# A change to a kernel

A Trainium2 kernel in raw Bass. Each change is traced through the code before it is run; then its result is given, and at the end why.

## The kernel

This version passes the check below.

~~~python
from contextlib import ExitStack
import concourse.bass as bass
from concourse import mybir
NF = 27
P = 128
ONE_HOT = (11, 12, 14, 15, 18, 19, 24, 25)
def dlrm_tower(nc, dense_ctx, ids, tables, w_top1, b_top1, w_top2, b_top2, w_top3, out):
    fp32 = mybir.dt.float32
    fp32r = mybir.dt.float32r
    fp16 = mybir.dt.float16
    u32 = mybir.dt.uint32
    ACT = mybir.ActivationFunctionType
    ALU = mybir.AluOpType
    B, ND = dense_ctx.shape
    D = tables[0].shape[1]
    H1, H2 = w_top1.shape[1], w_top2.shape[1]
    CH = B // P
    PAD = 32
    NS = P // PAD
    NG = P // NS
    STEP = 8
    NSTEP = NG // STEP
    QF = 4
    GATHERED = [f for f in range(NF) if f not in ONE_HOT]
    BATCHES = [GATHERED[i:i + QF] for i in range(0, len(GATHERED), QF)]
    NB = len(BATCHES)
    NT = len(ONE_HOT)
    V = tables[ONE_HOT[0]].shape[0]
    KT = 8
    VP = V // KT
    VP16 = VP // 16 * 16
    RING = 8
    EARLY = NB
    NK = (NF - 1) // 2
    PITCH = NF + NK
    KC = 3
    NR = NF // KC
    NP = NR * NK
    SPARE = P - NP
    DENSE = [range(0, SPARE), range(SPARE, ND), range(ND, ND)]
    KROWS = [NP + len(r) for r in DENSE]
    O1, O2 = H1 // P, H2 // P
    def runs(features):
        found = []
        for i, f in enumerate(features):
            if found and f == found[-1][1] + found[-1][2]:
                found[-1][2] += 1
            else:
                found.append([i, f, 1])
        return found
    def pair_row(n, m):
        return n * NF - n * (n + 1) // 2 + (m - n - 1)
    def w1_pieces():
        for n in range(NF - 1):
            count = min(NK, NF - 1 - n)
            yield pair_row(n, n + 1), count, n // NR, NK * (n % NR), 1
        for m in range(NK):
            for c in range(KC):
                lo, hi = max(m + NF - NK, c * NR), min(NF, (c + 1) * NR)
                if lo < hi:
                    k = m + NF - 1 - lo
                    yield pair_row(m, lo), hi - lo, c, NK * (lo - c * NR) + k, NK - 1
        for c, r in enumerate(DENSE):
            if len(r):
                yield NF * (NF - 1) // 2 + r.start, len(r), c, NP, 1
    W1_PIECES = list(w1_pieces())
    ctx = ExitStack()
    with ctx:
        def sb(name, shape, dt=fp32):
            return ctx.enter_context(nc.sbuf_tensor(name, shape, dt))
        def ps(name, shape):
            return ctx.enter_context(nc.psum_tensor(name, shape, fp32))
        def sem(name):
            return ctx.enter_context(nc.semaphore(name))
        ids_sb = sb("ids_sb", [P, CH, NF], u32)
        rows = [sb(f"rows{i}", [P, len(GATHERED), D]) for i in range(2)]
        rows_t = sb("rows_t", [D, CH, NG, NS, PAD])
        table = [sb(f"table{i}", [VP, KT, D]) for i in range(3)]
        table_hi = [sb(f"table_hi{i}", [VP, KT, D], fp32r) for i in range(3)]
        table_lo = [sb(f"table_lo{i}", [VP, KT, D], fp32r) for i in range(2)]
        one_hot = sb("one_hot", [VP, RING, B], fp32r)
        id_less_row = sb("id_less_row", [VP, NT, B], fp16)
        ids_f = sb("ids_f", [P, CH, NT])
        ids_t = sb("ids_t", [NT, B], fp16)
        pick = sb("pick", [NT, NT], fp16)
        first_row = sb("first_row", [P, 1])
        dots = sb("dots", [P, NF, NG])
        sym = sb("sym", [P, PAD, PITCH])
        pairs = sb("pairs", [P, NF, NK])
        z_t = sb("z_t", [P, CH, KC, P])
        h1 = sb("h1", [P, O1, P])
        h2 = sb("h2", [P, O2, P])
        y_sb = sb("y_sb", [P, CH])
        w1_sb = sb("w1_sb", [P, KC, H1])
        w2_sb = sb("w2_sb", [P, O1, H2])
        w3_sb = sb("w3_sb", [P, O2])
        b1_sb = sb("b1_sb", [P, O1])
        b2_sb = sb("b2_sb", [P, O2])
        dense_sb = sb("dense_sb", [P, CH, ND])
        dense_t = sb("dense_t", [ND, CH, P])
        ident = sb("ident", [P, P])
        ps_t = [ps(f"ps_t{i}", [P, QF, P]) for i in range(2)]
        ps_g = [ps(f"ps_g{i}", [P, STEP, P]) for i in range(2)]
        ps_rows = [ps_g[0][:, 0:4, :], ps_g[0][:, 4:8, :]]
        ps_ids = [ps_g[1][:, 0:4, :], ps_g[1][:, 4:8, :]]
        ps_act = ps("ps_act", [P, 4, P])
        ps_dve = ps("ps_dve", [P, 4, P])
        def mlp_banks(c):
            return (ps_act, ps_dve) if c < CH - 1 else (ps_g[0][:, 0:4, :], ps_g[0][:, 4:8, :])
        def ps_z(c):
            first, second = mlp_banks(c)
            return first[0:NP, 0:1, :], second[0:NP, 0:KC - 1, :]
        def ps_h(c, k, outputs):
            return mlp_banks(c)[k // (outputs // 2)][:, k % (outputs // 2), :]
        def ps_y(c):
            return mlp_banks(c)[0][:, 3, 0:1]
        Z_CHUNKS = [range(0, 1), range(1, KC)]
        Z_AT = NB - 2
        pads = rows_t[:, :, :, :, NF:PAD].rearrange("d c g s f -> d c (g s) f")
        sym_pairs = sym[:].rearrange("p n m -> p (n m)")[:, 1:1 + NF * (PITCH + 1)].rearrange(
            "p (n k) -> p n k", k=PITCH + 1)[:, :, 0:NK]
        ids_loaded = sem("ids_loaded")
        gathered = [[sem(f"gathered{i}_{q}") for q in range(NB)] for i in range(2)]
        dense_loaded = sem("dense_loaded")
        w1_loaded = sem("w1_loaded")
        w23_loaded = sem("w23_loaded")
        biases_loaded = sem("biases_loaded")
        ident_cleared = sem("ident_cleared")
        ident_ready = sem("ident_ready")
        pads_ready = sem("pads_ready")
        dense_transposed = sem("dense_transposed")
        dense_copied = sem("dense_copied")
        dense_placed = sem("dense_placed")
        rows_transposed = sem("rows_transposed")
        ids_converted = sem("ids_converted")
        ids_transposed = sem("ids_transposed")
        ids_t_ready = sem("ids_t_ready")
        pick_ready = sem("pick_ready")
        first_row_ready = sem("first_row_ready")
        ids_spread = sem("ids_spread")
        id_less_row_ready = sem("id_less_row_ready")
        table_loaded = [sem(f"table_loaded{i}") for i in range(3)]
        hi_ready = sem("hi_ready")
        lo_ready = sem("lo_ready")
        one_hot_ready = sem("one_hot_ready")
        one_hot_used = sem("one_hot_used")
        looked_up_copied = sem("looked_up_copied")
        products_done = sem("products_done")
        dots_by_dve = sem("dots_by_dve")
        dots_by_act = sem("dots_by_act")
        sym_blocks = sem("sym_blocks")
        pairs_ready = sem("pairs_ready")
        columns_repeated = sem("columns_repeated")
        z_transposed = sem("z_transposed")
        z_first = sem("z_first")
        z_rest = sem("z_rest")
        rows_t_copied = sem("rows_t_copied")
        layer1_done = sem("layer1_done")
        h1_first = sem("h1_first")
        h1_second = sem("h1_second")
        layer2_done = sem("layer2_done")
        h2_by_act = sem("h2_by_act")
        h2_by_dve = sem("h2_by_dve")
        layer3_done = sem("layer3_done")
        y_copied = sem("y_copied")
        out_stored = sem("out_stored")
        block = ctx.enter_context(nc.Block())
        @block.sync
        def _(sp):
            sp.dma_start(ids_sb[:], ids.rearrange("(p c) f -> p c f", c=CH)).then_inc(ids_loaded, 16)
            pieces = list(W1_PIECES)
            def load_w1(count):
                for row, count, c, p0, step in [pieces.pop(0) for _ in range(min(count, len(pieces)))]:
                    sp.dma_start(w1_sb[p0:p0 + step * (count - 1) + 1:step, c, :],
                                 w_top1[row:row + count, :]).then_inc(w1_loaded, 16)
            for t, f in enumerate(ONE_HOT):
                if t >= 3:
                    sp.wait_ge(lo_ready, t - 2)
                rows_of = tables[f].rearrange("(p k) d -> p k d", k=KT)
                sp.dma_start(table[t % 3][0:VP16], rows_of[0:VP16]).then_inc(table_loaded[t % 3], 16)
                sp.dma_start(table[t % 3][VP16:VP], rows_of[VP16:VP]).then_inc(table_loaded[t % 3], 16)
                if t == 1:
                    sp.dma_start(dense_sb[:], dense_ctx.rearrange("(p c) f -> p c f", c=CH)).then_inc(dense_loaded, 16)
                if t >= 2:
                    load_w1(6)
            load_w1(len(pieces))
            sp.dma_start(w2_sb[:], w_top2.rearrange("(p k) n -> p k n", k=O1)).then_inc(w23_loaded, 16)
            sp.dma_start(w3_sb[:], w_top3.rearrange("(p k) o -> p (k o)", k=O2)).then_inc(w23_loaded, 16)
            sp.dma_start(b1_sb[:], b_top1.rearrange("(p k) -> p k", k=O1)).then_inc(biases_loaded, 16)
            sp.dma_start(b2_sb[:], b_top2.rearrange("(p k) -> p k", k=O2)).then_inc(biases_loaded, 16)
            sp.wait_ge(dense_copied, 1)
            for k, r in enumerate(DENSE):
                if len(r):
                    sp.dma_start(z_t[NP:NP + len(r), :, k, :],
                                 dense_t[r.start:r.stop, :, :]).then_inc(dense_placed, 16)
            sp.wait_ge(y_copied, CH)
            sp.dma_start(out.rearrange("(p c) o -> p (c o)", c=CH), y_sb[:]).then_inc(out_stored, 16)
            sp.wait_ge(out_stored, 16)
        @block.gpsimd
        def _(pool):
            nc.gpsimd.memset(ident[:], 0.0).then_inc(ident_cleared, 1)
            pool.wait_ge(ident_cleared, 1)
            nc.gpsimd.affine_select(out=ident[:], in_=ident[:], compare_op=ALU.not_equal, fill=1.0, base=0,
                                    pattern=[[-1, P]], channel_multiplier=1).then_inc(ident_ready, 1)
            nc.gpsimd.iota(first_row[:], pattern=[[0, 1]], base=0, channel_multiplier=-KT,
                           allow_small_or_imprecise_dtypes=True).then_inc(first_row_ready, 1)
            nc.gpsimd.memset(pads[:, CH // 2:CH], 0.0).then_inc(pads_ready, 1)
            pool.wait_ge(ids_loaded, 16)
            for c in range(CH):
                for q, fs in enumerate(BATCHES):
                    if c >= 2:
                        pool.wait_ge(rows_transposed, NB * (c - 2) + q + 1)
                    for i, f in enumerate(fs):
                        nc.gpsimd.indirect_dma_start(
                            out=rows[c % 2][:, QF * q + i, :], out_offset=None, in_=tables[f],
                            in_offset=bass.IndirectOffsetOnAxis(ap=ids_sb[:, c, f:f + 1], axis=0),
                        ).then_inc(gathered[c % 2][q], 16)
        def copy_dots(copy, c, j, s):
            q = slice(PAD * s, PAD * (s + 1))
            return copy(dots[q, :, STEP * j:STEP * (j + 1)].rearrange("n m g -> n g m"),
                        ps_g[(NSTEP * c + j) % 2][q, :, NF * s:NF * (s + 1)])
        def repeat_columns(copy):
            return copy(sym[:, NF - NK:NF, NF:PITCH], sym[:, NF - NK:NF, 0:NK])
        @block.scalar
        def _(act):
            copy = nc.scalar.copy
            def copy_z(c):
                act.wait_ge(z_transposed, 2 * c + 1)
                copy(z_t[0:NP, c, 0:1, :], ps_z(c)[0]).then_inc(z_first, 1)
            def relu1(c):
                if c == 0:
                    act.wait_ge(biases_loaded, 32)
                act.wait_ge(layer1_done, 2 * c + 1)
                for k in range(0, O1 // 2):
                    last = nc.scalar.activation(h1[:, k, :], ps_h(c, k, O1), ACT.Relu, bias=b1_sb[:, k:k + 1])
                last.then_inc(h1_first, 1)
            def relu2(c):
                act.wait_ge(layer2_done, 2 * c + 1)
                for k in range(0, O2 // 2):
                    last = nc.scalar.activation(h2[:, k, :], ps_h(c, k, O2), ACT.Relu, bias=b2_sb[:, k:k + 1])
                last.then_inc(h2_by_act, 1)
            def copy_y(c):
                act.wait_ge(layer3_done, c + 1)
                copy(y_sb[:, c:c + 1], ps_y(c)).then_inc(y_copied, 1)
            def split_hi(t):
                act.wait_ge(table_loaded[t % 3], 32 * (t // 3 + 1))
                if t >= 3:
                    act.wait_ge(one_hot_used, KT * (t - 2))
                copy(table_hi[t % 3][:], table[t % 3][:]).then_inc(hi_ready, 1)
            def subtract_first_row(t):
                act.wait_ge(ids_spread, t + 1)
                nc.scalar.activation(id_less_row[:, t, :], ps_ids[t % 2][0:VP].rearrange("p c b -> p (c b)"),
                                     ACT.Identity, bias=first_row[0:VP, 0:1]).then_inc(id_less_row_ready, 1)
            def copy_looked_up(t):
                act.wait_ge(one_hot_used, KT * (t + 1))
                copy(rows_t[:, :, :, :, ONE_HOT[t]].rearrange("d c g s -> d c s g"),
                     ps_rows[t % 2].rearrange("d c (s g) -> d c s g", s=NS)).then_inc(looked_up_copied, 1)
            def copy_rows_t(b):
                c, q = divmod(b, NB)
                act.wait_ge(rows_transposed, b + 1)
                for i, f, n in runs(BATCHES[q]):
                    last = copy(rows_t[:, c, :, :, f:f + n].rearrange("d g s f -> d f s g"),
                                ps_t[b % 2][:, i:i + n, :].rearrange("d f (s g) -> d f s g", s=NS))
                last.then_inc(rows_t_copied, 1)
            act.wait_ge(ids_transposed, 1)
            copy(ids_t[:], ps_t[0][0:NT, :, :].rearrange("t c p -> t (c p)")).then_inc(ids_t_ready, 1)
            act.wait_ge(first_row_ready, 1)
            split_hi(0)
            subtract_first_row(0)
            subtract_first_row(1)
            split_hi(1)
            for t in range(NT):
                if t + 2 < NT:
                    subtract_first_row(t + 2)
                    split_hi(t + 2)
                copy_looked_up(t)
                if 1 <= t <= EARLY:
                    copy_rows_t(t - 1)
            for c in range(CH):
                for q in range(NB):
                    if q == Z_AT and c > 0:
                        copy_z(c - 1)
                    if q == NB - 1 and c > 0:
                        relu1(c - 1)
                    if NB * c + q >= EARLY:
                        copy_rows_t(NB * c + q)
                    if q == 1 and c > 1:
                        copy_y(c - 2)
                if c > 0:
                    act.wait_ge(sym_blocks, c)
                for j in range(NSTEP):
                    act.wait_ge(products_done, NSTEP * c + j + 1)
                    for s in range(0, NS // 2):
                        last = copy_dots(copy, c, j, s)
                    last.then_inc(dots_by_act, 1)
                if c == CH - 1:
                    act.wait_ge(sym_blocks, c + 1)
                    repeat_columns(copy).then_inc(columns_repeated, 1)
                if c > 0:
                    relu2(c - 1)
            copy_z(CH - 1)
            copy_y(CH - 2)
            relu1(CH - 1)
            relu2(CH - 1)
            copy_y(CH - 1)
        @block.vector
        def _(dve):
            copy = nc.vector.tensor_copy
            def copy_z(c):
                dve.wait_ge(z_transposed, 2 * c + 2)
                copy(z_t[0:NP, c, 1:KC, :], ps_z(c)[1]).then_inc(z_rest, 1)
            def relu1(c):
                if c == 0:
                    dve.wait_ge(biases_loaded, 32)
                dve.wait_ge(layer1_done, 2 * c + 2)
                for k in range(O1 // 2, O1):
                    last = nc.vector.tensor_scalar(h1[:, k, :], ps_h(c, k, O1), b1_sb[:, k:k + 1], 0.0,
                                                   ALU.add, ALU.max)
                last.then_inc(h1_second, 1)
            def relu2(c):
                dve.wait_ge(layer2_done, 2 * c + 2)
                for k in range(O2 // 2, O2):
                    last = nc.vector.tensor_scalar(h2[:, k, :], ps_h(c, k, O2), b2_sb[:, k:k + 1], 0.0,
                                                   ALU.add, ALU.max)
                last.then_inc(h2_by_dve, 1)
            nc.vector.memset(pads[:, 0:CH // 2], 0.0).then_inc(pads_ready, 1)
            dve.wait_ge(ident_ready, 1)
            copy(pick[:], ident[0:NT, 0:NT]).then_inc(pick_ready, 1)
            dve.wait_ge(ids_loaded, 16)
            for i, f, n in runs(ONE_HOT):
                last = copy(ids_f[:, :, i:i + n], ids_sb[:, :, f:f + n])
            last.then_inc(ids_converted, 1)
            for t in range(NT):
                dve.wait_ge(hi_ready, t + 1)
                dve.wait_ge(table_loaded[t % 3], 32 * (t // 3 + 1))
                if t >= 2:
                    dve.wait_ge(one_hot_used, KT * (t - 1))
                nc.vector.tensor_tensor(table_lo[t % 2][:], table[t % 3][:], table_hi[t % 3][:].bitcast(fp32),
                                        ALU.subtract).then_inc(lo_ready, 1)
                dve.wait_ge(id_less_row_ready, t + 1)
                for k in range(KT):
                    i = KT * t + k
                    if i >= RING:
                        dve.wait_ge(one_hot_used, i - RING + 1)
                    nc.vector.tensor_scalar(one_hot[:, i % RING, :], id_less_row[:, t, :], float(k), None,
                                            ALU.is_equal).then_inc(one_hot_ready, 1)
                if t == 1:
                    dve.wait_ge(dense_transposed, 1)
                    copy(dense_t[:], ps_dve[0:ND, :, :]).then_inc(dense_copied, 1)
            for c in range(CH):
                if c > 0:
                    copy_z(c - 1)
                    relu1(c - 1)
                for j in range(NSTEP):
                    dve.wait_ge(products_done, NSTEP * c + j + 1)
                    for s in range(NS // 2, NS):
                        last = copy_dots(copy, c, j, s)
                    last.then_inc(dots_by_dve, 1)
                dve.wait_ge(dots_by_dve, NSTEP * (c + 1))
                dve.wait_ge(dots_by_act, NSTEP * (c + 1))
                nc.vector.transpose(sym[:].rearrange("p n m -> p m n")[:, 0:NF, :], dots[:]).then_inc(sym_blocks, 1)
                dve.wait_ge(sym_blocks, c + 1)
                if c > 0:
                    dve.wait_ge(z_transposed, 2 * c)
                if c < CH - 1:
                    repeat_columns(copy).then_inc(columns_repeated, 1)
                copy(pairs[:, 0:NF - NK, :], sym_pairs[:, 0:NF - NK, :])
                dve.wait_ge(columns_repeated, c + 1)
                copy(pairs[:, NF - NK:NF, :], sym_pairs[:, NF - NK:NF, :]).then_inc(pairs_ready, 1)
                if c > 0:
                    relu2(c - 1)
            copy_z(CH - 1)
            relu1(CH - 1)
            relu2(CH - 1)
        @block.tensor
        def _(pe):
            def spread_ids(t):
                if t >= 2:
                    pe.wait_ge(id_less_row_ready, t - 1)
                nc.tensor.matmul(ps_ids[t % 2].rearrange("p c b -> p (c b)"), pick[:, t:t + 1].to_broadcast([NT, P]), ids_t[:],
                                 start=True, stop=True).then_inc(ids_spread, 1)
            def look_up(t):
                pe.wait_ge(hi_ready, t + 1)
                pe.wait_ge(lo_ready, t + 1)
                if t >= 2:
                    pe.wait_ge(looked_up_copied, t - 1)
                bank = ps_rows[t % 2].rearrange("d c b -> d (c b)")
                for k in range(KT):
                    i = KT * t + k
                    pe.wait_ge(one_hot_ready, i + 1)
                    nc.tensor.matmul(bank, table_hi[t % 3][:, k, :], one_hot[:, i % RING, :],
                                     start=(k == 0), stop=False)
                    last = nc.tensor.matmul(bank, table_lo[t % 2][:, k, :], one_hot[:, i % RING, :],
                                            start=False, stop=(k == KT - 1))
                    last.then_inc(one_hot_used, 1)
            def transpose_rows(b):
                c, q = divmod(b, NB)
                pe.wait_ge(gathered[c % 2][q], 16 * len(BATCHES[q]) * (c // 2 + 1))
                if b >= 2:
                    pe.wait_ge(rows_t_copied, b - 1)
                for i in range(len(BATCHES[q])):
                    last = nc.tensor.transpose(ps_t[b % 2][:, i, :], rows[c % 2][:, QF * q + i, :], ident[:])
                last.then_inc(rows_transposed, 1)
            def multiply_rows(c):
                pe.wait_ge(rows_t_copied, NB * (c + 1))
                if c == 0:
                    pe.wait_ge(looked_up_copied, NT)
                    pe.wait_ge(pads_ready, 2)
                for j in range(NSTEP):
                    t = NSTEP * c + j
                    if t >= 2:
                        pe.wait_ge(dots_by_act, t - 1)
                        pe.wait_ge(dots_by_dve, t - 1)
                    for i in range(STEP):
                        g = STEP * j + i
                        last = nc.tensor.matmul(ps_g[t % 2][:, i, 0:NS * NF],
                                                rows_t[:, c, g, :, :].rearrange("d s f -> d (s f)"),
                                                rows_t[:, c, g, :, 0:NF], start=True, stop=True)
                    last.then_inc(products_done, 1)
            def transpose_pairs(c):
                pe.wait_ge(pairs_ready, c + 1)
                if 0 < c < CH - 1:
                    pe.wait_ge(y_copied, c)
                for bank, ks in zip(ps_z(c), Z_CHUNKS):
                    for j, k in enumerate(ks):
                        last = nc.tensor.transpose(bank[:, j, :],
                                                   pairs[:, NR * k:NR * (k + 1), :].rearrange("p n k -> p (n k)"),
                                                   ident[:])
                    last.then_inc(z_transposed, 1)
            def layer1(c, half):
                if half == 0:
                    if c == 0:
                        pe.wait_ge(dense_copied, 1)
                        pe.wait_ge(dense_placed, 32)
                        pe.wait_ge(w1_loaded, 16 * len(W1_PIECES))
                for o in range(O1 // 2 * half, O1 // 2 * (half + 1)):
                    for k in range(KC):
                        if o == 0 and k == 0:
                            pe.wait_ge(z_first, c + 1)
                        if o == 0 and k == 1:
                            pe.wait_ge(z_rest, c + 1)
                        K = KROWS[k]
                        last = nc.tensor.matmul(ps_h(c, o, O1), w1_sb[0:K, k, o:H1:O1], z_t[0:K, c, k, :],
                                                start=(k == 0), stop=(k == KC - 1))
                last.then_inc(layer1_done, 1)
            def layer2(c):
                if c == 0:
                    pe.wait_ge(w23_loaded, 32)
                pe.wait_ge(h1_first, c + 1)
                for o in range(O2):
                    for k in range(O1):
                        if (o, k) == (0, O1 // 2):
                            pe.wait_ge(h1_second, c + 1)
                        last = nc.tensor.matmul(ps_h(c, o, O2), w2_sb[:, k, o:H2:O2], h1[:, k, :],
                                                start=(k == 0), stop=(k == O1 - 1))
                    last.then_inc(layer2_done, 1)
            def layer3(c):
                for k in range(O2):
                    pe.wait_ge(h2_by_dve if k else h2_by_act, c + 1)
                    last = nc.tensor.matmul(ps_y(c), h2[:, k, :], w3_sb[:, k:k + 1],
                                            start=(k == 0), stop=(k == O2 - 1))
                last.then_inc(layer3_done, 1)
            pe.wait_ge(ident_ready, 1)
            pe.wait_ge(ids_converted, 1)
            for c in range(CH):
                last = nc.tensor.transpose(ps_t[0][0:NT, c, :], ids_f[:, c, :], ident[:])
            last.then_inc(ids_transposed, 1)
            pe.wait_ge(ids_t_ready, 1)
            pe.wait_ge(pick_ready, 1)
            spread_ids(0)
            spread_ids(1)
            pe.wait_ge(dense_loaded, 16)
            for c in range(CH):
                last = nc.tensor.transpose(ps_dve[0:ND, c, :], dense_sb[:, c, :], ident[:])
            last.then_inc(dense_transposed, 1)
            for t in range(NT):
                look_up(t)
                if t + 2 < NT:
                    spread_ids(t + 2)
                if 1 <= t <= EARLY:
                    transpose_rows(t - 1)
            for c in range(CH):
                for q in range(NB):
                    if q == Z_AT and c > 0:
                        transpose_pairs(c - 1)
                    if q == NB - 1 and c > 0:
                        layer1(c - 1, 0)
                    if NB * c + q >= EARLY:
                        transpose_rows(NB * c + q)
                    if q == 1 and c > 1:
                        layer3(c - 2)
                if c > 0:
                    layer1(c - 1, 1)
                multiply_rows(c)
                if c > 0:
                    layer2(c - 1)
            transpose_pairs(CH - 1)
            layer3(CH - 2)
            layer1(CH - 1, 0)
            layer1(CH - 1, 1)
            layer2(CH - 1)
            layer3(CH - 1)
def kernel(**inputs):
    import numpy as np
    import concourse.bacc as bacc
    from concourse.bass_utils import run_bass_kernel_spmd
    nc = bacc.Bacc("TRN2", target_bir_lowering=False, num_devices=1)
    arrays, aps = {}, {}
    for name, value in inputs.items():
        a = np.ascontiguousarray(value)
        arrays[f"in_{name}"] = a.view(np.uint32) if name == "ids" else a
        aps[name] = nc.dram_tensor(f"in_{name}", a.shape, mybir.dt.from_np(arrays[f"in_{name}"].dtype),
                                   kind="ExternalInput").ap()
    out = nc.dram_tensor("out", (inputs["dense_ctx"].shape[0], 1), mybir.dt.float32, kind="ExternalOutput").ap()
    dlrm_tower(nc, aps["dense_ctx"], aps["ids"], [aps[f"tbl_{f}"] for f in range(NF)],
               aps["W_top1"], aps["b_top1"], aps["W_top2"], aps["b_top2"], aps["W_top3"], out)
    return run_bass_kernel_spmd(nc, [arrays], core_ids=[0]).results[0]["out"]
~~~

## The check

Each version is built for the chip and then run in the instruction-level simulator with its race detector on. The run must end, and the outputs must be finite and agree with the reference within bounds. A version can fail by a data race, a semaphore race, a deadlock, NaN or inf, wrong values, a read of memory that it has not written, or a refusal by the build. The simulator fills memory that was never written with NaN and refuses most reads of bytes that still belong to an earlier tile. The race detector takes semaphore waits and drains, with what follows from them, as order. Queue order serves between TensorE's matmuls and transposes, except in the row-tile case below; on another engine it does not order a compute instruction's write after an earlier compute instruction's read, whatever the distance. It also counts as data races, when nothing orders them, two engines on one PSUM bank and 32-partition quadrant, reads included; two matmuls from different row tiles of one tiling mode into one bank and quadrant; and two Pool instructions in which different Q7 cores both read or both write the same 16 partitions, the cores being counted from each operand's start partition. A wait on an engine's compute instruction covers its earlier compute instructions. Most reads of SBUF or PSUM bytes last written under another tensor's name are refused, padding included.

## Change 1, to the kernel above

~~~diff
--- before.py
+++ after.py
@@ -3,7 +3,8 @@
 from concourse import mybir
 NF = 27
 P = 128
-ONE_HOT = (11, 12, 14, 15, 18, 19, 24, 25)
+ONE_HOT = (11, 12, 14, 15, 18, 19, 24, 25, 10)
+FIRST_CHUNK = {10: 2}
 def dlrm_tower(nc, dense_ctx, ids, tables, w_top1, b_top1, w_top2, b_top2, w_top3, out):
     fp32 = mybir.dt.float32
     fp32r = mybir.dt.float32r
@@ -18,19 +19,22 @@
     PAD = 32
     NS = P // PAD
     NG = P // NS
+    LIVE = P - PAD + NF
     STEP = 8
     NSTEP = NG // STEP
     QF = 4
-    GATHERED = [f for f in range(NF) if f not in ONE_HOT]
-    BATCHES = [GATHERED[i:i + QF] for i in range(0, len(GATHERED), QF)]
-    NB = len(BATCHES)
     NT = len(ONE_HOT)
+    FROM = [FIRST_CHUNK.get(f, 0) for f in ONE_HOT]
+    GATHERED = [[f for f in range(NF) if f not in ONE_HOT or c < FIRST_CHUNK.get(f, 0)] for c in range(CH)]
+    BATCHES = [[fs[i:i + QF] for i in range(0, len(fs), QF)] for fs in GATHERED]
+    NB = len(BATCHES[0])
     V = tables[ONE_HOT[0]].shape[0]
     KT = 8
     VP = V // KT
     VP16 = VP // 16 * 16
+    WARM = (4, 2, 2)
     RING = 8
-    EARLY = NB
+    EARLY = 2 * NB
     NK = (NF - 1) // 2
     PITCH = NF + NK
     KC = 3
@@ -73,7 +77,7 @@
         def sem(name):
             return ctx.enter_context(nc.semaphore(name))
         ids_sb = sb("ids_sb", [P, CH, NF], u32)
-        rows = [sb(f"rows{i}", [P, len(GATHERED), D]) for i in range(2)]
+        rows = [sb(f"rows{i}", [P, len(GATHERED[0]), D]) for i in range(2)]
         rows_t = sb("rows_t", [D, CH, NG, NS, PAD])
         table = [sb(f"table{i}", [VP, KT, D]) for i in range(3)]
         table_hi = [sb(f"table_hi{i}", [VP, KT, D], fp32r) for i in range(3)]
@@ -88,8 +92,8 @@
         sym = sb("sym", [P, PAD, PITCH])
         pairs = sb("pairs", [P, NF, NK])
         z_t = sb("z_t", [P, CH, KC, P])
-        h1 = sb("h1", [P, O1, P])
-        h2 = sb("h2", [P, O2, P])
+        h1 = sb("h1", [P, 2, O1, P])
+        h2 = sb("h2", [P, 2, O2, P])
         y_sb = sb("y_sb", [P, CH])
         w1_sb = sb("w1_sb", [P, KC, H1])
         w2_sb = sb("w2_sb", [P, O1, H2])
@@ -99,6 +103,7 @@
         dense_sb = sb("dense_sb", [P, CH, ND])
         dense_t = sb("dense_t", [ND, CH, P])
         ident = sb("ident", [P, P])
+        nothing = sb("nothing", [P, 512], mybir.dt.bfloat16)
         ps_t = [ps(f"ps_t{i}", [P, QF, P]) for i in range(2)]
         ps_g = [ps(f"ps_g{i}", [P, STEP, P]) for i in range(2)]
         ps_rows = [ps_g[0][:, 0:4, :], ps_g[0][:, 4:8, :]]
@@ -127,7 +132,9 @@
         biases_loaded = sem("biases_loaded")
         ident_cleared = sem("ident_cleared")
         ident_ready = sem("ident_ready")
+        nothing_ready = sem("nothing_ready")
         pads_ready = sem("pads_ready")
+        dots_cleared = sem("dots_cleared")
         dense_transposed = sem("dense_transposed")
         dense_copied = sem("dense_copied")
         dense_placed = sem("dense_placed")
@@ -207,7 +214,7 @@
             nc.gpsimd.memset(pads[:, CH // 2:CH], 0.0).then_inc(pads_ready, 1)
             pool.wait_ge(ids_loaded, 16)
             for c in range(CH):
-                for q, fs in enumerate(BATCHES):
+                for q, fs in enumerate(BATCHES[c]):
                     if c >= 2:
                         pool.wait_ge(rows_transposed, NB * (c - 2) + q + 1)
                     for i, f in enumerate(fs):
@@ -216,7 +223,7 @@
                             in_offset=bass.IndirectOffsetOnAxis(ap=ids_sb[:, c, f:f + 1], axis=0),
                         ).then_inc(gathered[c % 2][q], 16)
         def copy_dots(copy, c, j, s):
-            q = slice(PAD * s, PAD * (s + 1))
+            q = slice(PAD * s, PAD * s + NF)
             return copy(dots[q, :, STEP * j:STEP * (j + 1)].rearrange("n m g -> n g m"),
                         ps_g[(NSTEP * c + j) % 2][q, :, NF * s:NF * (s + 1)])
         def repeat_columns(copy):
@@ -232,12 +239,17 @@
                     act.wait_ge(biases_loaded, 32)
                 act.wait_ge(layer1_done, 2 * c + 1)
                 for k in range(0, O1 // 2):
-                    last = nc.scalar.activation(h1[:, k, :], ps_h(c, k, O1), ACT.Relu, bias=b1_sb[:, k:k + 1])
+                    last = nc.scalar.activation(h1[:, c % 2, k, :], ps_h(c, k, O1), ACT.Relu, bias=b1_sb[:, k:k + 1])
                 last.then_inc(h1_first, 1)
+            def relu1_second(c):
+                act.wait_ge(layer1_done, 2 * c + 2)
+                for k in range(O1 // 2, O1):
+                    last = nc.scalar.activation(h1[:, c % 2, k, :], ps_h(c, k, O1), ACT.Relu, bias=b1_sb[:, k:k + 1])
+                last.then_inc(h1_second, 1)
             def relu2(c):
                 act.wait_ge(layer2_done, 2 * c + 1)
                 for k in range(0, O2 // 2):
-                    last = nc.scalar.activation(h2[:, k, :], ps_h(c, k, O2), ACT.Relu, bias=b2_sb[:, k:k + 1])
+                    last = nc.scalar.activation(h2[:, c % 2, k, :], ps_h(c, k, O2), ACT.Relu, bias=b2_sb[:, k:k + 1])
                 last.then_inc(h2_by_act, 1)
             def copy_y(c):
                 act.wait_ge(layer3_done, c + 1)
@@ -249,16 +261,17 @@
                 copy(table_hi[t % 3][:], table[t % 3][:]).then_inc(hi_ready, 1)
             def subtract_first_row(t):
                 act.wait_ge(ids_spread, t + 1)
-                nc.scalar.activation(id_less_row[:, t, :], ps_ids[t % 2][0:VP].rearrange("p c b -> p (c b)"),
+                nc.scalar.activation(id_less_row[:, t, P * FROM[t]:],
+                                     ps_ids[t % 2][0:VP, FROM[t]:, :].rearrange("p c b -> p (c b)"),
                                      ACT.Identity, bias=first_row[0:VP, 0:1]).then_inc(id_less_row_ready, 1)
             def copy_looked_up(t):
                 act.wait_ge(one_hot_used, KT * (t + 1))
-                copy(rows_t[:, :, :, :, ONE_HOT[t]].rearrange("d c g s -> d c s g"),
-                     ps_rows[t % 2].rearrange("d c (s g) -> d c s g", s=NS)).then_inc(looked_up_copied, 1)
+                copy(rows_t[:, FROM[t]:, :, :, ONE_HOT[t]].rearrange("d c g s -> d c s g"),
+                     ps_rows[t % 2][:, FROM[t]:, :].rearrange("d c (s g) -> d c s g", s=NS)).then_inc(looked_up_copied, 1)
             def copy_rows_t(b):
                 c, q = divmod(b, NB)
                 act.wait_ge(rows_transposed, b + 1)
-                for i, f, n in runs(BATCHES[q]):
+                for i, f, n in runs(BATCHES[c][q]):
                     last = copy(rows_t[:, c, :, :, f:f + n].rearrange("d g s f -> d f s g"),
                                 ps_t[b % 2][:, i:i + n, :].rearrange("d f (s g) -> d f s g", s=NS))
                 last.then_inc(rows_t_copied, 1)
@@ -274,35 +287,63 @@
                     subtract_first_row(t + 2)
                     split_hi(t + 2)
                 copy_looked_up(t)
-                if 1 <= t <= EARLY:
+                if t >= 1:
                     copy_rows_t(t - 1)
-            for c in range(CH):
-                for q in range(NB):
-                    if q == Z_AT and c > 0:
-                        copy_z(c - 1)
-                    if q == NB - 1 and c > 0:
-                        relu1(c - 1)
-                    if NB * c + q >= EARLY:
-                        copy_rows_t(NB * c + q)
-                    if q == 1 and c > 1:
-                        copy_y(c - 2)
-                if c > 0:
+            def dots_step(c, j):
+                if c > 0 and j == 0:
                     act.wait_ge(sym_blocks, c)
-                for j in range(NSTEP):
-                    act.wait_ge(products_done, NSTEP * c + j + 1)
-                    for s in range(0, NS // 2):
-                        last = copy_dots(copy, c, j, s)
-                    last.then_inc(dots_by_act, 1)
-                if c == CH - 1:
-                    act.wait_ge(sym_blocks, c + 1)
-                    repeat_columns(copy).then_inc(columns_repeated, 1)
-                if c > 0:
-                    relu2(c - 1)
-            copy_z(CH - 1)
-            copy_y(CH - 2)
-            relu1(CH - 1)
-            relu2(CH - 1)
-            copy_y(CH - 1)
+                if (c, j) == (0, 0):
+                    act.wait_ge(dots_cleared, 1)
+                act.wait_ge(products_done, NSTEP * c + j + 1)
+                for s in range(0, NS // 2):
+                    last = copy_dots(copy, c, j, s)
+                last.then_inc(dots_by_act, 1)
+            for b in range(NT - 1, 2 * NB - 1):
+                copy_rows_t(b)
+            dots_step(0, 0)
+            dots_step(0, 1)
+            copy_rows_t(2 * NB - 1)
+            dots_step(0, 2)
+            dots_step(0, 3)
+            dots_step(1, 0)
+            dots_step(1, 1)
+            copy_z(0)
+            dots_step(1, 2)
+            relu1(0)
+            copy_rows_t(2 * NB)
+            dots_step(1, 3)
+            copy_rows_t(2 * NB + 1)
+            copy_rows_t(2 * NB + 2)
+            relu2(0)
+            copy_rows_t(2 * NB + 3)
+            copy_y(0)
+            copy_rows_t(2 * NB + 4)
+            copy_z(1)
+            dots_step(2, 0)
+            copy_rows_t(3 * NB)
+            dots_step(2, 1)
+            relu1(1)
+            dots_step(2, 2)
+            copy_rows_t(3 * NB + 1)
+            dots_step(2, 3)
+            copy_rows_t(3 * NB + 2)
+            relu2(1)
+            copy_y(1)
+            copy_z(2)
+            copy_rows_t(3 * NB + 3)
+            relu1(2)
+            copy_rows_t(3 * NB + 4)
+            for j in range(NSTEP):
+                dots_step(3, j)
+            relu1_second(2)
+            act.wait_ge(sym_blocks, CH)
+            repeat_columns(copy).then_inc(columns_repeated, 1)
+            copy_z(3)
+            relu1(3)
+            relu2(2)
+            relu2(3)
+            copy_y(2)
+            copy_y(3)
         @block.vector
         def _(dve):
             copy = nc.vector.tensor_copy
@@ -314,15 +355,17 @@
                     dve.wait_ge(biases_loaded, 32)
                 dve.wait_ge(layer1_done, 2 * c + 2)
                 for k in range(O1 // 2, O1):
-                    last = nc.vector.tensor_scalar(h1[:, k, :], ps_h(c, k, O1), b1_sb[:, k:k + 1], 0.0,
+                    last = nc.vector.tensor_scalar(h1[:, c % 2, k, :], ps_h(c, k, O1), b1_sb[:, k:k + 1], 0.0,
                                                    ALU.add, ALU.max)
                 last.then_inc(h1_second, 1)
             def relu2(c):
                 dve.wait_ge(layer2_done, 2 * c + 2)
                 for k in range(O2 // 2, O2):
-                    last = nc.vector.tensor_scalar(h2[:, k, :], ps_h(c, k, O2), b2_sb[:, k:k + 1], 0.0,
+                    last = nc.vector.tensor_scalar(h2[:, c % 2, k, :], ps_h(c, k, O2), b2_sb[:, k:k + 1], 0.0,
                                                    ALU.add, ALU.max)
                 last.then_inc(h2_by_dve, 1)
+            nc.vector.memset(nothing[:], 0.0).then_inc(nothing_ready, 1)
+            nc.vector.memset(dots[:], 0.0).then_inc(dots_cleared, 1)
             nc.vector.memset(pads[:, 0:CH // 2], 0.0).then_inc(pads_ready, 1)
             dve.wait_ge(ident_ready, 1)
             copy(pick[:], ident[0:NT, 0:NT]).then_inc(pick_ready, 1)
@@ -342,20 +385,19 @@
                     i = KT * t + k
                     if i >= RING:
                         dve.wait_ge(one_hot_used, i - RING + 1)
-                    nc.vector.tensor_scalar(one_hot[:, i % RING, :], id_less_row[:, t, :], float(k), None,
+                    nc.vector.tensor_scalar(one_hot[:, i % RING, P * FROM[t]:], id_less_row[:, t, P * FROM[t]:], float(k), None,
                                             ALU.is_equal).then_inc(one_hot_ready, 1)
                 if t == 1:
                     dve.wait_ge(dense_transposed, 1)
                     copy(dense_t[:], ps_dve[0:ND, :, :]).then_inc(dense_copied, 1)
-            for c in range(CH):
-                if c > 0:
-                    copy_z(c - 1)
-                    relu1(c - 1)
-                for j in range(NSTEP):
-                    dve.wait_ge(products_done, NSTEP * c + j + 1)
-                    for s in range(NS // 2, NS):
-                        last = copy_dots(copy, c, j, s)
-                    last.then_inc(dots_by_dve, 1)
+            def dots_step(c, j):
+                if (c, j) == (0, 0):
+                    dve.wait_ge(dots_cleared, 1)
+                dve.wait_ge(products_done, NSTEP * c + j + 1)
+                for s in range(NS // 2, NS):
+                    last = copy_dots(copy, c, j, s)
+                last.then_inc(dots_by_dve, 1)
+            def pick_pairs(c):
                 dve.wait_ge(dots_by_dve, NSTEP * (c + 1))
                 dve.wait_ge(dots_by_act, NSTEP * (c + 1))
                 nc.vector.transpose(sym[:].rearrange("p n m -> p m n")[:, 0:NF, :], dots[:]).then_inc(sym_blocks, 1)
@@ -367,56 +409,79 @@
                 copy(pairs[:, 0:NF - NK, :], sym_pairs[:, 0:NF - NK, :])
                 dve.wait_ge(columns_repeated, c + 1)
                 copy(pairs[:, NF - NK:NF, :], sym_pairs[:, NF - NK:NF, :]).then_inc(pairs_ready, 1)
-                if c > 0:
-                    relu2(c - 1)
-            copy_z(CH - 1)
-            relu1(CH - 1)
-            relu2(CH - 1)
+            for j in range(NSTEP):
+                dots_step(0, j)
+            pick_pairs(0)
+            dots_step(1, 0)
+            dots_step(1, 1)
+            copy_z(0)
+            dots_step(1, 2)
+            relu1(0)
+            dots_step(1, 3)
+            pick_pairs(1)
+            relu2(0)
+            copy_z(1)
+            dots_step(2, 0)
+            dots_step(2, 1)
+            dots_step(2, 2)
+            relu1(1)
+            dots_step(2, 3)
+            pick_pairs(2)
+            relu2(1)
+            copy_z(2)
+            for j in range(NSTEP):
+                dots_step(3, j)
+            pick_pairs(3)
+            copy_z(3)
+            relu1(3)
+            relu2(2)
+            relu2(3)
         @block.tensor
         def _(pe):
             def spread_ids(t):
                 if t >= 2:
                     pe.wait_ge(id_less_row_ready, t - 1)
-                nc.tensor.matmul(ps_ids[t % 2].rearrange("p c b -> p (c b)"), pick[:, t:t + 1].to_broadcast([NT, P]), ids_t[:],
+                nc.tensor.matmul(ps_ids[t % 2][:, FROM[t]:, :].rearrange("p c b -> p (c b)"),
+                                 pick[:, t:t + 1].to_broadcast([NT, P]), ids_t[:, P * FROM[t]:],
                                  start=True, stop=True).then_inc(ids_spread, 1)
             def look_up(t):
                 pe.wait_ge(hi_ready, t + 1)
                 pe.wait_ge(lo_ready, t + 1)
                 if t >= 2:
                     pe.wait_ge(looked_up_copied, t - 1)
-                bank = ps_rows[t % 2].rearrange("d c b -> d (c b)")
+                bank = ps_rows[t % 2][:, FROM[t]:, :].rearrange("d c b -> d (c b)")
                 for k in range(KT):
                     i = KT * t + k
                     pe.wait_ge(one_hot_ready, i + 1)
-                    nc.tensor.matmul(bank, table_hi[t % 3][:, k, :], one_hot[:, i % RING, :],
+                    nc.tensor.matmul(bank, table_hi[t % 3][:, k, :], one_hot[:, i % RING, P * FROM[t]:],
                                      start=(k == 0), stop=False)
-                    last = nc.tensor.matmul(bank, table_lo[t % 2][:, k, :], one_hot[:, i % RING, :],
+                    last = nc.tensor.matmul(bank, table_lo[t % 2][:, k, :], one_hot[:, i % RING, P * FROM[t]:],
                                             start=False, stop=(k == KT - 1))
                     last.then_inc(one_hot_used, 1)
             def transpose_rows(b):
                 c, q = divmod(b, NB)
-                pe.wait_ge(gathered[c % 2][q], 16 * len(BATCHES[q]) * (c // 2 + 1))
+                pe.wait_ge(gathered[c % 2][q], 16 * sum(len(BATCHES[e][q]) for e in range(c % 2, c + 1, 2)))
                 if b >= 2:
                     pe.wait_ge(rows_t_copied, b - 1)
-                for i in range(len(BATCHES[q])):
+                for i in range(len(BATCHES[c][q])):
                     last = nc.tensor.transpose(ps_t[b % 2][:, i, :], rows[c % 2][:, QF * q + i, :], ident[:])
                 last.then_inc(rows_transposed, 1)
-            def multiply_rows(c):
-                pe.wait_ge(rows_t_copied, NB * (c + 1))
-                if c == 0:
-                    pe.wait_ge(looked_up_copied, NT)
-                    pe.wait_ge(pads_ready, 2)
-                for j in range(NSTEP):
-                    t = NSTEP * c + j
-                    if t >= 2:
-                        pe.wait_ge(dots_by_act, t - 1)
-                        pe.wait_ge(dots_by_dve, t - 1)
-                    for i in range(STEP):
-                        g = STEP * j + i
-                        last = nc.tensor.matmul(ps_g[t % 2][:, i, 0:NS * NF],
-                                                rows_t[:, c, g, :, :].rearrange("d s f -> d (s f)"),
-                                                rows_t[:, c, g, :, 0:NF], start=True, stop=True)
-                    last.then_inc(products_done, 1)
+            def multiply_rows(c, j):
+                if j == 0:
+                    pe.wait_ge(rows_t_copied, NB * (c + 1))
+                    if c == 0:
+                        pe.wait_ge(looked_up_copied, NT)
+                        pe.wait_ge(pads_ready, 2)
+                t = NSTEP * c + j
+                if t >= 2:
+                    pe.wait_ge(dots_by_act, t - 1)
+                    pe.wait_ge(dots_by_dve, t - 1)
+                for i in range(STEP):
+                    g = STEP * j + i
+                    last = nc.tensor.matmul(ps_g[t % 2][0:LIVE, i, 0:NS * NF],
+                                            rows_t[:, c, g, :, :].rearrange("d s f -> d (s f)")[:, 0:LIVE],
+                                            rows_t[:, c, g, :, 0:NF], start=True, stop=True)
+                last.then_inc(products_done, 1)
             def transpose_pairs(c):
                 pe.wait_ge(pairs_ready, c + 1)
                 if 0 < c < CH - 1:
@@ -443,28 +508,34 @@
                         last = nc.tensor.matmul(ps_h(c, o, O1), w1_sb[0:K, k, o:H1:O1], z_t[0:K, c, k, :],
                                                 start=(k == 0), stop=(k == KC - 1))
                 last.then_inc(layer1_done, 1)
-            def layer2(c):
+            def layer2(c, o):
                 if c == 0:
                     pe.wait_ge(w23_loaded, 32)
                 pe.wait_ge(h1_first, c + 1)
-                for o in range(O2):
-                    for k in range(O1):
-                        if (o, k) == (0, O1 // 2):
-                            pe.wait_ge(h1_second, c + 1)
-                        last = nc.tensor.matmul(ps_h(c, o, O2), w2_sb[:, k, o:H2:O2], h1[:, k, :],
-                                                start=(k == 0), stop=(k == O1 - 1))
-                    last.then_inc(layer2_done, 1)
+                for k in range(O1):
+                    if k == O1 // 2:
+                        pe.wait_ge(h1_second, c + 1)
+                    last = nc.tensor.matmul(ps_h(c, o, O2), w2_sb[:, k, o:H2:O2], h1[:, c % 2, k, :],
+                                            start=(k == 0), stop=(k == O1 - 1))
+                last.then_inc(layer2_done, 1)
             def layer3(c):
                 for k in range(O2):
                     pe.wait_ge(h2_by_dve if k else h2_by_act, c + 1)
-                    last = nc.tensor.matmul(ps_y(c), h2[:, k, :], w3_sb[:, k:k + 1],
+                    last = nc.tensor.matmul(ps_y(c), h2[:, c % 2, k, :], w3_sb[:, k:k + 1],
                                             start=(k == 0), stop=(k == O2 - 1))
                 last.then_inc(layer3_done, 1)
             pe.wait_ge(ident_ready, 1)
+            def keep_busy(count):
+                for _ in range(count):
+                    nc.tensor.matmul(ps_g[0][:, 0:4, :].rearrange("p c b -> p (c b)"), nothing[:, 0:P], nothing[:],
+                                     start=True, stop=True)
+            pe.wait_ge(nothing_ready, 1)
+            keep_busy(WARM[0])
             pe.wait_ge(ids_converted, 1)
             for c in range(CH):
                 last = nc.tensor.transpose(ps_t[0][0:NT, c, :], ids_f[:, c, :], ident[:])
             last.then_inc(ids_transposed, 1)
+            keep_busy(WARM[1])
             pe.wait_ge(ids_t_ready, 1)
             pe.wait_ge(pick_ready, 1)
             spread_ids(0)
@@ -473,33 +544,64 @@
             for c in range(CH):
                 last = nc.tensor.transpose(ps_dve[0:ND, c, :], dense_sb[:, c, :], ident[:])
             last.then_inc(dense_transposed, 1)
+            keep_busy(WARM[2])
             for t in range(NT):
                 look_up(t)
                 if t + 2 < NT:
                     spread_ids(t + 2)
-                if 1 <= t <= EARLY:
+                if t >= 1:
                     transpose_rows(t - 1)
-            for c in range(CH):
-                for q in range(NB):
-                    if q == Z_AT and c > 0:
-                        transpose_pairs(c - 1)
-                    if q == NB - 1 and c > 0:
-                        layer1(c - 1, 0)
-                    if NB * c + q >= EARLY:
-                        transpose_rows(NB * c + q)
-                    if q == 1 and c > 1:
-                        layer3(c - 2)
-                if c > 0:
-                    layer1(c - 1, 1)
-                multiply_rows(c)
-                if c > 0:
-                    layer2(c - 1)
-            transpose_pairs(CH - 1)
-            layer3(CH - 2)
-            layer1(CH - 1, 0)
-            layer1(CH - 1, 1)
-            layer2(CH - 1)
-            layer3(CH - 1)
+            for b in range(NT - 1, 2 * NB - 1):
+                transpose_rows(b)
+            multiply_rows(0, 0)
+            multiply_rows(0, 1)
+            transpose_rows(2 * NB - 1)
+            multiply_rows(0, 2)
+            multiply_rows(0, 3)
+            multiply_rows(1, 0)
+            multiply_rows(1, 1)
+            transpose_pairs(0)
+            multiply_rows(1, 2)
+            layer1(0, 0)
+            transpose_rows(2 * NB)
+            layer1(0, 1)
+            multiply_rows(1, 3)
+            transpose_rows(2 * NB + 1)
+            transpose_rows(2 * NB + 2)
+            layer2(0, 0)
+            layer2(0, 1)
+            transpose_rows(2 * NB + 3)
+            layer3(0)
+            transpose_rows(2 * NB + 4)
+            transpose_pairs(1)
+            multiply_rows(2, 0)
+            transpose_rows(3 * NB)
+            multiply_rows(2, 1)
+            layer1(1, 0)
+            multiply_rows(2, 2)
+            layer1(1, 1)
+            transpose_rows(3 * NB + 1)
+            multiply_rows(2, 3)
+            transpose_rows(3 * NB + 2)
+            layer2(1, 0)
+            layer2(1, 1)
+            layer3(1)
+            transpose_pairs(2)
+            transpose_rows(3 * NB + 3)
+            layer1(2, 0)
+            transpose_rows(3 * NB + 4)
+            for j in range(NSTEP):
+                multiply_rows(3, j)
+            layer1(2, 1)
+            layer2(2, 0)
+            transpose_pairs(3)
+            layer1(3, 0)
+            layer1(3, 1)
+            layer2(2, 1)
+            layer2(3, 0)
+            layer2(3, 1)
+            layer3(2)
+            layer3(3)
 def kernel(**inputs):
     import numpy as np
     import concourse.bacc as bacc
~~~

### Trace

**1. Hunks, in order.**
- `ONE_HOT` gains 10 and `FIRST_CHUNK = {10: 2}`. NT = 9 and FROM = [0]*8+[2].
- `GATHERED`/`BATCHES` become per-chunk lists. `LIVE`, `WARM` and `EARLY` change.
- `rows` is sized by `GATHERED[0]`. `h1` and `h2` gain a dimension of 2, and `nothing` is new.
- Semaphores `nothing_ready` and `dots_cleared` are new.
- Pool iterates `BATCHES[c]`.
- `copy_dots` takes 27 partitions per quadrant.
- ScalarE gets `relu1_second`, `FROM` slices and an unrolled schedule. VectorE gets two memsets, `FROM` slices, `pick_pairs` and an unrolled schedule.
- TensorE gets `FROM` slices, a summed `gathered` count, `multiply_rows(c, j)`, `layer2(c, o)`, `keep_busy` and an unrolled schedule.

**2. Batches.** `ps_rows` has 4 chunks, so CH = 4 and B = 512. Chunks 0 and 1 gather 19 features (18 plus feature 10), giving lengths 4,4,4,4,3. Chunks 2 and 3 gather 18, giving 4,4,4,4,2. NB = 5 for all, so `divmod(b, NB)` holds. Chunk 0, q=2 is [8,9,10,13]; chunk 2, q=2 is [8,9,13,16], with runs (0,8,2),(2,13,1),(3,16,1), matching the `ps_t` positions. Is the gather count right? For c=2, q=4 the wait is 16*(3+2) = 80; the second round starts only after `rows_transposed` ≥ 5, itself after the first 48. It closes.

**3. Feature 10 by one-hot.** `runs(ONE_HOT)` ends with (8,10,1), so `ids_f[:, :, 8:9]` is written. `ids_t` and `pick` have 9 rows, all written before use. For t=8, `spread_ids` writes `ps_ids[0][:, 2:, :]` (256 columns), ScalarE writes `id_less_row[:, 8, 256:]`, VectorE writes `one_hot[:, i % 8, 256:]`, and TensorE reads exactly `P * FROM[t]:`. No unwritten half is read. `copy_looked_up(8)` writes `rows_t[:, 2:, :, :, 10]`; chunks 0 and 1 of feature 10 come from `copy_rows_t`. The bytes are disjoint and all chunks are covered. Chunk layout agrees: columns of `ids_t` are (c p), and ids are split as "(p c)".

Is table 10 of V rows? `V` comes from table 11 and the shapes are not printed; this stays open as a small risk.

**4. Lookup ring at t=8.** `table[2]` load waits `lo_ready` ≥ 6, after t=5's subtraction. `split_hi(8)` waits `one_hot_used` ≥ 48, so look-ups through t=5 are complete. `look_up(8)` waits `looked_up_copied` ≥ 7, freeing bank `ps_rows[0]` from t=6. `table_loaded[2]` reaches 96. Closed.

**5. keep_busy.** `nothing` is written whole by VectorE and `nothing_ready` is awaited. Operands are bf16 with 128 stationary columns and 512 moving columns, one bank of fp32 output, `ps_g[0][:, 0:4]`. The next user is `look_up(0)` on TensorE with `start=True`; nobody reads between. No other engine touches that bank then. Closed.

**6. Narrowed products.** LIVE = 123. The product writes partitions 0..122; `copy_dots` reads 0–26, 32–58, 64–90, 96–122, all written. `rows_t` columns read include pads, guarded by `pads_ready` ≥ 2. `dots` partitions 27–31 of each quadrant are read by `nc.vector.transpose`; who writes them? `memset(dots[:], 0.0)`, and both engines wait `dots_cleared` at (0,0). VectorE performs the transpose after its own wait. Start partitions 0, 32, 64 and 96 are unchanged. Closed.

**7. dots and sym reuse.** ScalarE waits `sym_blocks` ≥ c at `dots_step(c, 0)`. VectorE waits `sym_blocks` ≥ c+1 inside `pick_pairs(c)`, before `dots_step(c+1, 0)`. The next transpose into `sym` waits on `dots_by_dve`, whose instructions come after the earlier reads of `sym`, so those are covered. `pairs` rewriting waits `z_transposed` ≥ 2c.

**8. First part of the schedule.** The table loop issues T0..T7 on TensorE and their copies on ScalarE, then 8. `multiply_rows(0,0)` needs 5 copies and `looked_up_copied` 9; ScalarE has done all of that. T9 needs 8 copies; met. Product t=4 needs 10 copies; ScalarE does copy 9 after `dots_step(0,1)`, with T9 already issued. t=5 needs 4 dots from each engine. `transpose_pairs(0)` needs `pairs_ready` 1, for which VectorE needs only chunk 0 dots. t=6 needs 5 dots: ScalarE's (1,0) precedes `copy_z(0)`. `layer1(0,0)` is followed by T10 (9 copies needed), then `layer1(0,1)` releases VectorE's `relu1(0)`. t=7 needs 6 dots; (1,1) precedes on both engines. T12 needs 11 copies; copy 10 is before `dots_step(1,3)`. No cycle.

**9. Middle.** T13 needs 12 copies; copies 11 and 12 precede `relu2(0)` on ScalarE. `layer3(0)` needs VectorE's `relu2(0)`, which follows `pick_pairs(1)`, which needs 8 dots from ScalarE, already issued. `transpose_pairs(1)` needs `y_copied` 1, done before copy 14. t=8 needs 15 copies. VectorE's `relu1(1)` waits `layer1_done` 4, issued before product (2,3), which it needs next. `layer3(1)`, `copy_y(1)`, then `transpose_pairs(2)` with `y_copied` 2: consistent.

**10. Tail.** T18 needs 17 copies, T19 needs 18; met before and after `relu1(2)`. Products (3,j) alternate with dots on both engines. `layer1(2,1)` gives `layer1_done` 6; ScalarE runs `relu1_second(2)`, then `repeat_columns` after `sym_blocks` 4; VectorE completes `pick_pairs(3)`; then `transpose_pairs(3)`. `layer2_done` is 5,6 for chunk 2 and 7,8 for chunk 3, matching 2c+1 and 2c+2. `layer3_done` 3 and 4 release `copy_y(2)` and `copy_y(3)`. No deadlock.

**11. `h1_second` from two engines.** Increments 1, 2, 4 are VectorE's and 3 is ScalarE's. Can 3 overtake 2? `relu1_second(2)` waits `layer1_done` 6, which TensorE issues after `layer2(1, 0)` waited for 2. Can 4 overtake 3? `relu1(3)` waits `layer1_done` 8, issued after `layer2(2, 0)` waited for 3. The order is fixed, so no semaphore race.

**12. Banks and buffers of the MLP.** Chunks 0–2 use `ps_act`/`ps_dve`; chunk 3 uses the two banks of `ps_g[0]`, free because `pairs_ready` 4 follows all dots. `layer2(c,0)` writes the first bank after `h1_first`; `layer2(c,1)` writes the second after `h1_second`, awaited already. `layer3` writes the first bank only after `h2_by_act`. The Trainium skill treats any two engines on one bank and quadrant as a collision; each bank handover here has a wait. `h1[:, 0]` is rewritten by `relu1(2)` after `layer1_done` 5, later in TensorE than `layer2(0,*)`; the skill states matmuls complete in program order. `relu1(3)` likewise follows `layer2(1,*)`; `h2` likewise, `layer3(0)` before `layer2_done` 5 and `layer3(1)` before 7.

**13. rows_t overlap.** While products of chunk 0 run, copies 8 and 9 write chunk 1; during chunk 1, copy 10 writes chunk 2; during chunk 2, copies 15–17 write chunk 3. Each product's j=0 waits its own chunk's copies. Disjoint.

**14. Space.** Taking O1 = 8, growth is about 7 KiB (h1 4, h2 1, `nothing` 1, `id_less_row` 1), and the total comes to roughly 190 KiB against about 208 KiB usable.

**15. Weighing.** No fault was found. The riskiest access is the mixed-engine `h1[:, 0, O1 // 2:O1]` and its `h1_second`, closed by `pe.wait_ge(h1_second, c + 1)` in `layer2`. What remains open is the unseen shape of table 10. The forecast is a pass.

Verdict before the run: it passes the check (chance of passing: 88 in 100).

### Result

The version passed the check.

## Why change 1 passed

A near version deadlocked:

~~~text
DeadlockException: Deadlock detected!
simulate(): machine quiescent with 28 timeline(s) still parked — deadlock:
  core 0 I-131: parked on SemWait { wait: SyncWait { sync_type: semaphore, id: 156, ant_name: Some("y_copied"), wait_mode: sem_ge_imm, wait_value: Some(4), wait_reg: None }, receive_overhead_ns: 0 }
  core 0 I-1467: parked on SemWait { wait: SyncWait { sync_type: semaphore, id: 156, ant_name: Some("y_copied"), wait_mode: sem_ge_imm, wait_value: Some(2), wait_reg: None }, receive_overhead_ns: 29 }
[cut]
~~~

From that version to this one (the hunks that bear on the fault; 6 others are left out):

~~~diff
--- before.py
+++ after.py
@@ -329,9 +329,9 @@
             copy_rows_t(3 * NB + 2)
             relu2(1)
+            copy_y(1)
             copy_z(2)
             copy_rows_t(3 * NB + 3)
             relu1(2)
             copy_rows_t(3 * NB + 4)
-            copy_y(1)
             for j in range(NSTEP):
                 dots_step(3, j)
@@ -586,9 +586,9 @@
             layer2(1, 0)
             layer2(1, 1)
+            layer3(1)
             transpose_pairs(2)
             transpose_rows(3 * NB + 3)
             layer1(2, 0)
             transpose_rows(3 * NB + 4)
-            layer3(1)
             for j in range(NSTEP):
                 multiply_rows(3, j)
~~~

The tightest place is the handover of the chunk 2 accumulator banks. TensorE's `transpose_pairs(2)` runs `pe.wait_ge(y_copied, c)` with c = 2, because `if 0 < c < CH - 1` holds for c = 1 and 2. The second `y_copied` increment comes from ScalarE's `copy_y(1)`, which waits `layer3_done` ≥ 2, and `layer3(1)` supplies that.

The passing version issues `layer3(1)` before `transpose_pairs(2)` and `copy_y(1)` before `copy_z(2)`. The wait can therefore be met.

The near version placed `layer3(1)` after `transpose_pairs(2)`. TensorE stopped at `y_copied` ≥ 2, ahead of the only matmuls that could produce it. Its ScalarE order was also closed: `copy_z(2)` needs `z_transposed` 5 from `transpose_pairs(2)`, yet stood before `copy_y(1)`. So both moves are needed; moving only one is not run.

The message shows I-1467 parked on `y_copied` with value 2, which fits that TensorE wait. I-131, parked on value 4, is likely the output store's `sp.wait_ge(y_copied, CH)`, a consequence.

The deciding rule comes from the code: each engine's stream stops at its own wait, so the producer must not sit behind it.

On a chip. No chip run of this version is shown, and a pass in the simulator leaves that open.

The trace in hindsight. The forecast was right. Step 9 decided it: "`layer3(1)`, `copy_y(1)`, then `transpose_pairs(2)` with `y_copied` 2" is exactly the order the near version lacked, though the step did not spell out the cycle. Step 10 is false where it says of the counts for T18 and T19 "met before and after `relu1(2)`": the 17th and 18th copies are `copy_rows_t(3 * NB + 1)` and `copy_rows_t(3 * NB + 2)`, both before `relu1(2)`. The conclusion stands. Step 13 is false where it has copy 17 write during chunk 2's products: `copy_rows_t(3 * NB + 2)` waits for `transpose_rows(3 * NB + 2)`, which TensorE issues after `multiply_rows(2, 3)`; its conclusion stands too. Step 14 assumed O1 = 8 and guessed 190 KiB; the build settles that space suffices. Step 3 left the shape of table 10 open; the pass settles it for these inputs.

To carry over. When a loop schedule is unrolled by hand across engines, check for each wait that neither its producer, nor an instruction ahead of the producer on its own engine, nor anything that these wait on, followed in turn, sits behind that wait; here `y_copied` links TensorE's `layer3(1)`, ScalarE's `copy_y(1)` and TensorE's `transpose_pairs(2)`.
